# A change to a kernel

A Trainium2 kernel in raw Bass. Each change is traced through the code before it is run; then its result is given, and at the end why.

## The inputs

From the reference program:

~~~python
kernel_name = 'mk_conv_seq_d2_conv_nchw512_r2_a267be'
~~~

The reference program's inputs, by name, type and shape:

~~~text
x: float32 [8, 256, 32, 32]
L0_conv_gamma: float32 [256]
L0_conv_beta: float32 [256]
L0_conv_w_qkv: float32 [768, 256]
L0_conv_b_qkv: float32 [768]
L0_conv_w_proj: float32 [256, 256]
L0_conv_b_proj: float32 [256]
L1_conv_gn_w: float32 [256]
L1_conv_gn_b: float32 [256]
L1_conv_qkv_w: float32 [768, 256]
L1_conv_proj_w: float32 [256, 256]
L1_conv_proj_b: float32 [256]
~~~

## The kernel

This version passes the check below.

~~~python
from contextlib import ExitStack
import numpy as np
import concourse.bass as bass
from concourse import mybir
F32 = mybir.dt.float32
F32R = mybir.dt.float32r
ALU = mybir.AluOpType
ACT = mybir.ActivationFunctionType
AX = mybir.AxisListType
LAYERS, B, C, S = 2, 8, 256, 1024
HEADS, GROUPS = 8, 32
EPS = 1e-5
HD = C // HEADS
SCALE = float(HD) ** -0.5
P = 128
CT = C // P
HG = HEADS // CT
NT = S // P
HALF = 512
NH = S // HALF
BLOCKS = LAYERS * B
SLOTS = BLOCKS * CT
UNITS = NH * NT * HG
KROWS = 3 * HD
MROW = KROWS
POOLED = 7
POOLED_END = (6, 6, 4)
QUARTERS = 2 * NH
STAGE_DMAS = 2 * 3
ROW_DMAS = 16 * (NT // NH)
RING = 3
TILES = 6
MAX_GROUP = HG * NH
LEAD = 8
AHEAD = NT * HG + LEAD
LATER = 1
PV_AT = 3
PV_TILES = 2
DENSE_AT = (6, 9)
SUMS_AT = 19
SUMS_AT_END = 11
ROWS_AT = 7
START_PARTS = (0, 2, 1, 3)
V_AT, QK_AT = (1, 3, 5, 7), (1, 3)
V_OUT_AFTER, LOW_AFTER = (3, 5), (7, 11, 15, 19)
BUSY = 3, 12
STATS_AT = (37, 39, 42, 44)
GN_AT = 6
NORMALISE_AT = (13, 17, 25, 29)
LOOP_FROM, LOOP_SLOTS = 1, 4
LOOPS = (SLOTS - 4) // LOOP_SLOTS
HALVES = NH * SLOTS
END = HALVES - len(POOLED_END)
def pooled_in(half):
    return POOLED if half < END else POOLED_END[half - END]
def added(half, k):
    return sum(pooled_in(h) - 1 for h in range(half)) + k
def summed_at(half):
    hf = half % NH
    return half // NH + hf, (SUMS_AT if half < END else SUMS_AT_END) + (1 - hf) * UNITS // NH
class Slot:
    def __init__(self, n, j, phase):
        self.n, self.j = n, j
        self.g = phase % 2
        self.qk = phase % 2
        self.v = (phase // 2) % 2
        self.phase = phase
def plain(n):
    return Slot(n, n // 2, n % 4)
def looped(i, k):
    return Slot(LOOP_SLOTS * i + LOOP_FROM + k, 2 * i + (LOOP_FROM + k) // 2, (LOOP_FROM + k) % 4)
def write_slots(slot):
    for n in range(SLOTS):
        slot(plain(n), first=n == 0, has_next=n + 1 < SLOTS, has_second=n + 2 < SLOTS, has_third=n + 3 < SLOTS)
def max_unit_at(n, u):
    w = AHEAD + u
    return (n, w) if w < UNITS else (n + 1, w - UNITS)
def row_at(slot_n, u):
    e = (AHEAD + u) // MAX_GROUP
    return NT * slot_n + e
def max_ring():
    order = [("max", w) for w in range(AHEAD)]
    for n in range(SLOTS):
        for u in range(UNITS):
            w = UNITS * n + AHEAD + u
            if w < UNITS * SLOTS:
                order.append(("max", w))
            order += [("sums", half) for half in range(max(0, NH * n - 1), NH * n + NH) if summed_at(half) == (n, u)]
    order.append(("sums", HALVES - 1))
    return order
MAX_RING = max_ring()
MAX_PLACE = {use: place for place, use in enumerate(MAX_RING)}
def maxima_to(w):
    return w + 1 - AHEAD
def rows_to(row):
    return row + 1 - AHEAD // MAX_GROUP
def dense_at(u, later=0):
    v = u - later - DENSE_AT[0]
    step, part = divmod(v, 2 * HG)
    if part not in (0, DENSE_AT[1] - DENSE_AT[0]):
        return None, None
    return step, int(part > 0)
def attention_layers(nc, x, w_qkv, w_proj, pars, bias_v, bias_proj, group_in, out):
    nc.disable_value_cache = True
    ctx = ExitStack()
    with ctx:
        def sb(name, shape, dt=F32):
            return ctx.enter_context(nc.sbuf_tensor(name, shape, dt))
        def bank(name):
            return ctx.enter_context(nc.psum_tensor(name, [P, HALF], F32))
        def sem(name):
            return ctx.enter_context(nc.semaphore(name))
        between = nc.dram_tensor("between", [B, CT, P, S], F32).ap()
        wq = sb("wq", [P, CT, 3 * C])
        wp = sb("wp", [P, CT, C])
        bv = sb("bv", [P, HALF])
        par = sb("par", [P, 2, 8])
        bp = sb("bp", [P, CT])
        group = sb("group", [P, P])
        ones = sb("ones", [P, HD])
        eps = sb("eps", [P, CT])
        neg_half = sb("neg_half", [P, CT])
        xn = [sb(f"xn{b}", [P, CT, S]) for b in range(2)]
        stats = sb("stats", [P, CT, NH, 6])
        mv = sb("mv", [P, CT, QUARTERS, 2])
        sq4 = sb("sq4", [P, CT, QUARTERS])
        channel_mv = sb("channel_mv", [P, CT, 2])
        inv_count = sb("inv_count", [P, CT, QUARTERS])
        sq = sb("sq", [P, CT])
        gm = sb("gm", [P, CT, 2])
        var = sb("var", [P, CT])
        rstd = sb("rstd", [P, CT])
        gn_a = sb("gn_a", [P, CT])
        gn_c = sb("gn_c", [P, CT])
        stage = {w: sb("stage_" + w, [P, S], F32R) for w in ("qh", "ql", "kh", "kl")}
        qs = [sb(f"qs{b}", [P, HG, S], F32R) for b in range(2)]
        ks = [sb(f"ks{b}", [P, HG, S], F32R) for b in range(2)]
        v = [sb(f"v{b}", [P, NT, C]) for b in range(2)]
        pt = [sb(f"pt{b}", [P, HG, HALF]) for b in range(TILES)]
        acc = [sb(f"acc{b}", [P, HG, HALF]) for b in range(NH)]
        raw_max = sb("raw_max", [P, 2, NT // NH, NH])
        neg_max = sb("neg_max", [P, HG, NT // NH], F32R)
        raw = sb("raw", [P, HALF])
        turned = sb("turned", [P, HALF])
        rden = sb("rden", [P, HALF // HD])
        att = sb("att", [P, CT, S])
        res = sb("res", [P, CT * NH, HALF])
        ps_s = ctx.enter_context(nc.psum_tensor("ps_s", [P, 2 * RING * HALF], F32))
        def score_bank(b):
            return ps_s[:, b * HALF:(b + 1) * HALF]
        ps_m = [score_bank(b) for b in range(RING)]
        ps_t = [score_bank(b) for b in (4, 5, 3)]
        ps_v = bank("ps_v")
        ps_d = bank("ps_d")
        loaded = sem("constants_loaded")
        weights = sem("weights_loaded")
        wproj_loaded = sem("wproj_loaded")
        x_loaded = sem("x_loaded")
        res_loaded = sem("res_loaded")
        stored = sem("stored")
        staged = [sem(f"staged_head{h}") for h in range(HG)]
        constants_set = sem("constants_set")
        ones_row_set = sem("ones_row_set")
        bn_done = sem("bn_done")
        mv_done = sem("mv_done")
        mv_summed = sem("mv_summed")
        gm_ready = sem("gm_ready")
        gm_done = sem("gm_done")
        gn_step = sem("gn_step")
        xn_done = sem("xn_done")
        qk_ready = sem("qk_ready")
        qkh_done = sem("qkh_done")
        qkl_done = sem("qkl_done")
        v_ready = sem("v_ready")
        v_done = sem("v_done")
        proj_ready = sem("proj_ready")
        proj_done = sem("proj_done")
        sm_ready = sem("sm_ready")
        max_done = sem("max_done")
        wide_done = sem("wide_done")
        neg_done = sem("neg_done")
        row_loaded = [sem(f"row_loaded_head{h}") for h in range(HG)]
        st_ready = sem("st_ready")
        exp_done = sem("exp_done")
        pv_done = sem("pv_done")
        pool_added = sem("pool_added")
        last_tile_added = sem("last_tile_added")
        sum_ready = sem("sum_ready")
        raw_done = sem("raw_done")
        divide_step = sem("divide_step")
        norm_done = sem("norm_done")
        start_banks = [ps_d] + ps_m
        last_bank = ps_m[(MAX_PLACE["sums", HALVES - 1] + 1) % RING]
        def tile_of(half, t):
            return pt[(NT * half + t) % TILES]
        block = ctx.enter_context(nc.Block())
        @block.sync
        def _(sp):
            def load_block(layer, src, image, parity):
                for ct in range(CT):
                    sp.dma_start(xn[parity][:, ct, :], src[image, ct]).then_inc(x_loaded, 16)
                sp.dma_start(par[:, parity, :], pars[layer]).then_inc(x_loaded, 16)
            def load_weights(layer):
                sp.dma_start(wq[:, :, :], w_qkv[layer]).then_inc(weights, 16)
                sp.dma_start(bv[:, :], bias_v[layer]).then_inc(weights, 16)
            def load_residual(layer, src, image):
                for ct in range(CT):
                    sp.dma_start(res[:, NH * ct:NH * ct + NH, :],
                                 src[image, ct].rearrange("p (h s) -> p h s", h=NH)).then_inc(res_loaded, 16)
                sp.dma_start(bp[:, :], bias_proj[layer]).then_inc(res_loaded, 16)
            def store_piece(dst, j, image, piece):
                sp.wait_ge(proj_done, CT * NH * j + piece + 1)
                h, ct = piece // CT, piece % CT
                sp.dma_start(dst[image, ct][:, h * HALF:(h + 1) * HALF],
                             res[:, NH * ct + h, :]).then_inc(stored, 16)
            def stage_head(n, b, h):
                if h == 0:
                    sp.wait_ge(qkl_done, 4 * n + 4)
                for dst, parts in ((ks[b], ("kh", "kl", "kh")), (qs[b], ("qh", "qh", "ql"))):
                    for r, part in enumerate(parts):
                        sp.dma_start(dst[HD * r:HD * (r + 1), h, :].bitcast(F32),
                                     stage[part][HD * h:HD * (h + 1), :].bitcast(F32)).then_inc(staged[h], 16)
            def load_row(row, b, e):
                hf, h = e // HG, e % HG
                if row < AHEAD // MAX_GROUP:
                    sp.wait_ge(wide_done, NT // NH * (row + 1))
                else:
                    sp.wait_ge(neg_done, rows_to(row))
                for t in range(NT // NH):
                    c = hf * HALF + t * P
                    sp.dma_start(qs[b][MROW:MROW + 1, h, c:c + P].bitcast(F32), neg_max[:, h, t:t + 1].bitcast(F32),
                                 allow_slow_non_contiguous=True).then_inc(row_loaded[h], 16)
            def slot_row(s, u, has_next=True):
                e = row_at(0, u)
                if e < NT:
                    load_row(row_at(s.n, u), s.qk, e)
                elif has_next:
                    load_row(row_at(s.n, u), 1 - s.qk, e - NT)
            load_block(0, x, 0, 0)
            sp.dma_start(group[:, :], group_in).then_inc(loaded, 16)
            load_weights(0)
            sp.wait_ge(x_loaded, 48)
            load_block(0, x, 1, 1)
            sp.dma_start(wp[:, :, :], w_proj[0]).then_inc(wproj_loaded, 16)
            def stage_queries(h):
                for r, part in enumerate(("qh", "qh", "ql")):
                    sp.dma_start(qs[0][HD * r:HD * (r + 1), h, :].bitcast(F32),
                                 stage[part][HD * h:HD * (h + 1), :].bitcast(F32)).then_inc(staged[h], 16)
            def stage_keys(h, rows):
                for r in rows:
                    part = ("kh", "kl", "kh")[r]
                    sp.dma_start(ks[0][HD * r:HD * (r + 1), h, :].bitcast(F32),
                                 stage[part][HD * h:HD * (h + 1), :].bitcast(F32)).then_inc(staged[h], 16)
            sp.wait_ge(qkl_done, NH)
            stage_queries(0)
            sp.wait_ge(qkl_done, 2 * NH)
            stage_keys(0, (0, 1))
            stage_queries(1)
            stage_queries(2)
            stage_queries(3)
            stage_keys(3, (0, 1, 2))
            for e in range(AHEAD // MAX_GROUP):
                load_row(e, 0, e)
            def slot(s, next_layer=None, dsrc=None, ddst=None, done_layer=None, has_next=True):
                if has_next and not (isinstance(s.n, int) and s.n == 0):
                    sp.wait_ge(st_ready, UNITS * s.n)
                for u in range(0, UNITS, MAX_GROUP):
                    if has_next and u < HG * MAX_GROUP:
                        stage_head(s.n + 1, 1 - s.qk, u // MAX_GROUP)
                    slot_row(s, u + ROWS_AT, has_next)
                    piece = u // MAX_GROUP
                    if s.g == 1 and piece == LOAD_AT and next_layer is not None:
                        sp.wait_ge(qkl_done, 4 * (2 * s.j + 2))
                        load_block(next_layer, x if next_layer == 0 else between, s.j + 2 - B * next_layer, s.v)
                    if s.g == 1 and piece == RESIDUAL_AT:
                        if not (isinstance(s.j, int) and s.j == 0):
                            sp.wait_ge(stored, 16 * CT * NH * s.j)
                        load_residual(done_layer, dsrc, s.j - B * done_layer)
                    if s.g == 0 and ddst is not None and piece < CT * NH:
                        store_piece(ddst, s.j - 1, s.j - 1 - B * done_layer, piece)
            def body(i, next_layer, done_layer):
                dsrc, ddst = (x, between) if done_layer == 0 else (between, out)
                for k in range(LOOP_SLOTS):
                    s = looped(i, k)
                    if isinstance(i, int) and s.n == 2 * B - 2:
                        sp.wait_ge(qk_ready, 4 * 2 * B)
                        sp.wait_ge(v_done, 4 * B)
                        load_weights(1)
                    slot(s, next_layer, dsrc, ddst, done_layer)
                    if isinstance(i, int) and s.g == 0 and s.j == B:
                        sp.dma_start(wp[:, :, :], w_proj[1]).then_inc(wproj_loaded, 16)
            slot(plain(0))
            turn = B // 2 - 1
            body(0, 0, 0)
            for i in range(1, turn):
                body(i, 0, 0)
            body(turn, 1, 0)
            for i in range(turn + 1, LOOPS):
                body(i, 1, 1)
            for n in range(LOOP_FROM + LOOPS * LOOP_SLOTS, SLOTS):
                slot(plain(n), None, between, out, 1, n + 1 < SLOTS)
            for piece in range(CT * NH):
                store_piece(out, BLOCKS - 1, B - 1, piece)
            sp.wait_ge(stored, 16 * CT * NH * BLOCKS)
        @block.tensor
        def _(pe):
            def scores_t(s, u, has_third):
                hf, t, h = u // (NT * HG), u // HG % NT, u % HG
                if UNITS * s.n + u >= RING:
                    pe.wait_ge(exp_done, UNITS * s.n + u - RING + 1)
                else:
                    pe.wait_ge(wide_done, AHEAD // 2 - (0 if u == 2 else 2))
                if t == 0:
                    pe.wait_ge(row_loaded[h], ROW_DMAS * (NH * s.n + hf + 1))
                pe.matmul(ps_t[(UNITS * s.n + u) % RING][:, :], ks[s.qk][0:KROWS + 1, h, t * P:(t + 1) * P],
                          qs[s.qk][0:KROWS + 1, h, hf * HALF:(hf + 1) * HALF],
                          start=True, stop=True).then_inc(st_ready, 1)
            def max_bank_free(place):
                if place >= RING:
                    kind, number = MAX_RING[place - RING]
                    if kind == "max" and number < AHEAD:
                        pe.wait_ge(wide_done, number // 2 + 1)
                    elif kind == "max":
                        pe.wait_ge(max_done, maxima_to(number))
                    else:
                        pe.wait_ge(norm_done, number + 1)
            def scores_for_max(slot_n, slot_qk, u):
                n, w = max_unit_at(slot_n, u)
                b = slot_qk if w >= AHEAD else 1 - slot_qk
                hf, h, t, kf = w // (NT * HG), w // MAX_GROUP % HG, w // NH % (NT // NH), w % NH
                if w % MAX_GROUP == 0 and hf == 0:
                    pe.wait_ge(staged[h], 16 * STAGE_DMAS * (n + 1))
                place = MAX_PLACE["max", UNITS * n + w]
                max_bank_free(place)
                c = hf * HALF + t * P
                pe.matmul(ps_m[place % RING][:, :], qs[b][0:KROWS, h, c:c + P],
                          ks[b][0:KROWS, h, kf * HALF:(kf + 1) * HALF],
                          start=True, stop=True).then_inc(sm_ready, 1)
            def weighted_values(s, hf, t):
                half = NH * s.n + hf
                pe.wait_ge(exp_done, HG * (NT * half + t + 1))
                if t == 0:
                    if isinstance(half, int) and half == 0:
                        pe.wait_ge(qkl_done, 4 + 3)
                    else:
                        pe.wait_ge(raw_done, half)
                    if hf == 0:
                        pe.wait_ge(v_done, 4 * s.j + 4)
                        if s.g == 0 and 0 < s.n < SLOTS - 2:
                            pe.wait_ge(gm_done, s.j + 2)
                for h in range(HG):
                    c = (s.g * HG + h) * HD
                    mm = pe.matmul(ps_v[HD * h:HD * (h + 1), :], v[s.v][:, t, c:c + HD],
                                   tile_of(half, t)[:, h, :], start=(t == 0), stop=(t == NT - 1))
                mm.then_inc(pv_done, 1)
            def sums(half, tiles, first=True, last=True):
                place = MAX_PLACE["sums", half]
                if first:
                    max_bank_free(place)
                for k, t in enumerate(tiles):
                    if t == ALL_BUT_LAST:
                        pe.wait_ge(last_tile_added, 16 * (half + 1))
                    elif t == POOLED_TILES:
                        pe.wait_ge(pool_added, added(half, pooled_in(half) - 1))
                    else:
                        pe.wait_ge(exp_done, HG * (NT * half + t + 1))
                    tile = acc[half % NH] if t < 0 else tile_of(half, t)
                    for h in range(HG):
                        mm = pe.matmul(ps_m[place % RING][HD * h:HD * (h + 1), :], ones[:, :], tile[:, h, :],
                                       start=first and k == 0, stop=last and k == len(tiles) - 1)
                if last:
                    mm.then_inc(sum_ready, 1)
            def project_qk(g, parity, r, kt, bank=ps_d):
                which, hf = r // NH, r % NH
                c = which * C + g * P
                mm = pe.matmul(bank[:, :], wq[:, kt, c:c + P], xn[parity][:, kt, hf * HALF:(hf + 1) * HALF],
                               start=(kt == 0), stop=(kt == CT - 1))
                if kt == CT - 1:
                    mm.then_inc(qk_ready, 1)
            def project_v(parity, r, t, bank=ps_d):
                for kt in range(CT):
                    mm = pe.matmul(bank[:, t * C:(t + 1) * C], xn[parity][:, kt, (2 * r + t) * P:(2 * r + t + 1) * P],
                                   wq[:, kt, 2 * C:3 * C], start=(kt == 0), stop=(kt == CT - 1))
                if t == 1:
                    mm.then_inc(v_ready, 1)
            def project_out(piece, kt, bank=ps_d):
                hf, ct = piece // CT, piece % CT
                mm = pe.matmul(bank[:, :], wp[:, kt, ct * P:(ct + 1) * P],
                               att[:, kt, hf * HALF:(hf + 1) * HALF], start=(kt == 0), stop=(kt == CT - 1))
                if kt == CT - 1:
                    mm.then_inc(proj_ready, 1)
            def group_stats(j, bank):
                pe.wait_ge(mv_summed, j + 1)
                mm = pe.matmul(bank[:, 0:2 * CT], group[:, :], channel_mv[:, :, :], start=True, stop=True)
                mm.then_inc(gm_ready, 1)
            def dense(s, u, first, has_next, has_second):
                step, part = dense_at(u)
                if step is None:
                    return
                if step < 0:
                    if has_next and not first:
                        project_qk(1 - s.g, s.v if s.g == 0 else 1 - s.v, 3, part)
                    return
                r = step % 4
                if step < 4:
                    if s.g == 0 and not first:
                        if part == 0:
                            if r == 0:
                                pe.wait_ge(qkl_done, 4 * (s.n + 1) + 4)
                            else:
                                pe.wait_ge(proj_done, 4 * (s.j - 1) + r)
                            pe.wait_ge(norm_done, NH * s.n - 1 + r // CT)
                            if r == 0 and s.j == B + 1:
                                pe.wait_ge(wproj_loaded, 32)
                        project_out(r, part)
                    if s.g == 1 and has_second:
                        if part == 0:
                            if r == 0:
                                pe.wait_ge(qkl_done, 4 * (s.n + 1) + 4)
                            else:
                                pe.wait_ge(v_done, 4 * (s.j + 1) + r)
                        project_v(1 - s.v, r, part)
                elif has_second:
                    if part == 0:
                        if r:
                            pe.wait_ge(qkl_done, 4 * (s.n + 2) + r)
                        elif s.g == 1:
                            pe.wait_ge(v_done, 4 * (s.j + 1) + 4)
                        else:
                            pe.wait_ge(xn_done, CT * NH * (s.j + 2))
                            if s.n == 2 * B - 2:
                                pe.wait_ge(weights, 64)
                            if not first:
                                pe.wait_ge(proj_done, 4 * s.j)
                    project_qk(s.g, 1 - s.v, r, part)
                elif not has_next and LAST_OUT <= step < LAST_OUT + CT:
                    piece = step - LAST_OUT
                    if part == 0:
                        pe.wait_ge(proj_done, 4 * s.j + piece)
                        pe.wait_ge(norm_done, NH * s.n + 1)
                    project_out(piece, part)
            def slot(s, first=False, has_next=True, has_second=True, has_third=True):
                prev = None if first else Slot(s.n - 1, s.j - (1 - s.g), (s.phase + 3) % 4)
                for u in range(UNITS):
                    scores_t(s, u, has_third)
                    dense(s, u, first, has_next, has_second)
                    if s.g == 0 and has_second and not first and u == GN_AT:
                        pe.wait_ge(raw_done, NH * s.n)
                        group_stats(s.j + 1, ps_v)
                    if has_next or AHEAD + u < UNITS:
                        scores_for_max(s.n, s.qk, u)
                    for half in range(max(0, NH * s.n - 1), NH * s.n + 1):
                        if summed_at(half) == (s.n, u):
                            if half < END:
                                sums(half, (ALL_BUT_LAST,))
                            else:
                                sums(half, (*range(pooled_in(half), NT), POOLED_TILES))
                    if not has_next and u == LAST_SUMS_AT:
                        sums(HALVES - 1, (*range(POOLED_END[-1], NT - 2), POOLED_TILES), last=False)
                    if u % (PV_TILES * HG) == PV_AT:
                        for done in range(u // HG - PV_TILES, u // HG):
                            if done >= 0:
                                weighted_values(s, done // NT, done % NT)
                            elif not first:
                                weighted_values(prev, NH - 1, NT + done)
                    if not has_next and u == LAST_KT0_AT:
                        pe.wait_ge(proj_done, 4 * (BLOCKS - 1) + CT)
                        pe.wait_ge(norm_done, HALVES - 2)
                        project_out(CT, 0)
                    if not has_next and u == LAST_KT0_AT + 1:
                        max_bank_free(MAX_PLACE["sums", HALVES - 1] + 1)
                        project_out(CT + 1, 0, last_bank)
            def keep_busy(count):
                for _ in range(count):
                    pe.matmul(ps_t[0][:, 0:P], group[:, :], group[:, :], start=True, stop=True)
            START_BANKS = (ps_v, ps_d)
            def scores_for_wide_max(w, last=True):
                h, t, kf = w // MAX_GROUP, w // NH % (NT // NH), w % NH
                if w % MAX_GROUP == 0:
                    pe.wait_ge(staged[h % HG], 16 * STAGE_DMAS)
                if w % 2 == 0 and w >= 2 * RING:
                    pe.wait_ge(wide_done, w // 2 - RING + 1)
                hf, h = h // HG, h % HG
                c = hf * HALF + t * P
                mm = pe.matmul(score_bank(w % (2 * RING)), qs[0][0:KROWS, h, c:c + P],
                               ks[0][0:KROWS, h, kf * HALF:(kf + 1) * HALF], start=True, stop=True)
                if last:
                    mm.then_inc(sm_ready, 1)
            pe.wait_ge(loaded, 16)
            keep_busy(BUSY[0])
            group_stats(0, ps_v)
            keep_busy(BUSY[1])
            pe.wait_ge(weights, 32)
            pe.wait_ge(wproj_loaded, 16)
            for r in range(4):
                if r < NH:
                    pe.wait_ge(xn_done, CT * (r + 1))
                for kt in range(CT):
                    project_qk(0, 0, r, kt, start_banks[r])
                if r == 1:
                    pe.wait_ge(gm_done, 1)
                    group_stats(1, ps_v)
            for r, bank in enumerate(START_BANKS):
                if r == 0:
                    pe.wait_ge(gm_done, 2)
                else:
                    pe.wait_ge(qkl_done, 1)
                for t in range(2):
                    project_v(0, r, t, bank)
            for w in range(AHEAD):
                group_of, place = divmod(w, MAX_GROUP)
                if w >= MAX_GROUP and place not in QK_AT:
                    scores_for_wide_max(w, last=False)
                scores_for_wide_max(w)
                if group_of == 0 and place in V_AT:
                    r, t = 2 + V_AT.index(place) // 2, V_AT.index(place) % 2
                    if t == 0:
                        pe.wait_ge(v_done, r - 1)
                    project_v(0, r, t, START_BANKS[r % 2])
                if group_of >= 1 and place in QK_AT:
                    r, kt = group_of - 1, QK_AT.index(place)
                    if kt == 0:
                        if r < 2:
                            pe.wait_ge(v_done, 3 + r)
                        else:
                            pe.wait_ge(qkl_done, 4 + r - 1)
                    project_qk(1, 0, r, kt, START_BANKS[r % 2])
            pe.wait_ge(ones_row_set, 2)
            write_slots(slot)
            last = plain(SLOTS - 1)
            for t in range(NT - PV_TILES, NT):
                sums(HALVES - 1, (t,), first=False, last=t == NT - 1)
                weighted_values(last, NH - 1, t)
            pe.wait_ge(norm_done, HALVES)
            project_out(CT, 1)
            project_out(CT + 1, 1, last_bank)
        @block.scalar
        def _(act):
            def exp(s, u):
                half_of, t, h = u // (NT * HG), u // HG % NT, u % HG
                half = NH * s.n + half_of
                before = NT * half + t - TILES
                if h == 0 and before >= 0:
                    act.wait_ge(pv_done, before + 1)
                    old, k = divmod(before, NT)
                    if k < pooled_in(old):
                        act.wait_ge(pool_added, added(old, max(1, k)))
                    elif old < END:
                        act.wait_ge(last_tile_added, 16 * (old + 1))
                    else:
                        act.wait_ge(sum_ready, old + 1)
                act.wait_ge(st_ready, UNITS * s.n + u + 1)
                act.activation(tile_of(half, t)[:, h, :], ps_t[(UNITS * s.n + u) % RING][:, :], ACT.Exp, scale=SCALE).then_inc(exp_done, 1)
            def values_out(half):
                act.wait_ge(pv_done, NT * half + NT)
                if not (isinstance(half, int) and half == 0):
                    act.wait_ge(norm_done, half)
                act.activation(raw[:, :], ps_v[:, :], ACT.Identity).then_inc(raw_done, 1)
            def qk_high(n, g, parity, r, bank=ps_d):
                which, hf = r // NH, r % NH
                if r == 0 and not (isinstance(n, int) and n == 0):
                    for h in range(HG):
                        act.wait_ge(staged[h], 16 * STAGE_DMAS * n)
                act.wait_ge(qk_ready, 4 * n + r + 1)
                dst = stage["qh" if which == 0 else "kh"]
                act.activation(dst[:, hf * HALF:(hf + 1) * HALF], bank[:, :], ACT.Identity,
                               bias=par[:, parity, 4 + 2 * which + g:5 + 2 * which + g]).then_inc(qkh_done, 1)
            def group_stats_out(j, bank):
                act.wait_ge(gm_ready, j + 1)
                act.activation(gm[:, :, :], bank[:, 0:2 * CT].rearrange("p (c k) -> p c k", c=CT),
                               ACT.Identity).then_inc(gm_done, 1)
            def normalise(j, parity, part):
                ct, cols = part // NH, slice(part % NH * HALF, (part % NH + 1) * HALF)
                act.wait_ge(gn_step, GN_STEPS * (j + 1))
                act.activation(xn[parity][:, ct, cols], xn[parity][:, ct, cols], ACT.Identity,
                               scale=gn_a[:, ct:ct + 1], bias=gn_c[:, ct:ct + 1]).then_inc(xn_done, 1)
            def slot(s, first=False, has_next=True, has_second=True, has_third=True):
                for u in range(UNITS):
                    exp(s, u)
                    if u == PV_AT + LATER and not first:
                        values_out(NH * s.n - 1)
                    if u == PV_AT + LATER + UNITS // NH:
                        values_out(NH * s.n)
                    if s.g == 0 and has_second and not first and u == GN_AT + LATER:
                        group_stats_out(s.j + 1, ps_v)
                    if s.g == 0 and has_second and not first and u in NORMALISE_AT:
                        normalise(s.j + 1, 1 - s.v, NORMALISE_AT.index(u))
                    step, part = dense_at(u, LATER)
                    if part == 1 and step < 0 and has_next and not first:
                        qk_high(s.n + 1, 1 - s.g, s.v if s.g == 0 else 1 - s.v, 3)
                    if part == 1 and step >= 4 and has_second:
                        qk_high(s.n + 2, s.g, 1 - s.v, step - 4)
            group_stats_out(0, ps_v)
            for part in START_PARTS:
                normalise(0, 0, part)
            for r in range(4):
                qk_high(0, 0, 0, r, start_banks[r])
                if r == 1:
                    group_stats_out(1, ps_v)
            act.wait_ge(qkl_done, 2 * NH)
            for h, rows in ((0, (2,)), (1, (0, 1, 2)), (2, (0, 1, 2))):
                for r in rows:
                    part = ("kh", "kl", "kh")[r]
                    act.dma_start(ks[0][HD * r:HD * (r + 1), h, :].bitcast(F32),
                                  stage[part][HD * h:HD * (h + 1), :].bitcast(F32)).then_inc(staged[h], 16)
            for r in range(4):
                qk_high(1, 1, 0, r, ps_v if r % 2 == 0 else ps_d)
                normalise(1, 1, r)
            write_slots(slot)
            values_out(NH * SLOTS - 1)
        @block.vector
        def _(dve):
            def max_unit(slot_n, u):
                n, w = max_unit_at(slot_n, u)
                e, t, kf = w // MAX_GROUP, w // NH % (NT // NH), w % NH
                dve.wait_ge(sm_ready, UNITS * n + w + 1)
                if w % MAX_GROUP == 0 and rows_to(NT * n + e - 2) > 0:
                    dve.wait_ge(neg_done, rows_to(NT * n + e - 2))
                dve.tensor_reduce(raw_max[:, e % 2, t, kf:kf + 1], ps_m[MAX_PLACE["max", UNITS * n + w] % RING][:, :],
                                  AX.X, ALU.max)\
                   .then_inc(max_done, 1)
                if w % MAX_GROUP == MAX_GROUP - 1:
                    dve.wait_ge(max_done, maxima_to(UNITS * n + w))
                    if not (isinstance(n, int) and NT * n + e < HG):
                        dve.wait_ge(row_loaded[e % HG], ROW_DMAS * (NH * n + e // HG))
                    dve.tensor_reduce(neg_max[:, e % HG, :], raw_max[:, e % 2, :, :], AX.X, ALU.max,
                                      negate=True).then_inc(neg_done, 1)
            def wide_max(p):
                e, t = divmod(p, NT // NH)
                dve.wait_ge(sm_ready, 2 * p + 2)
                if t == 0 and e >= HG:
                    dve.wait_ge(row_loaded[e % HG], ROW_DMAS)
                b = 2 * p % (2 * RING)
                dve.tensor_reduce(neg_max[:, e % HG, t:t + 1], ps_s[:, b * HALF:(b + 2) * HALF], AX.X, ALU.max,
                                  negate=True).then_inc(wide_done, 1)
            def qk_low(n, g, parity, r, bank=ps_d):
                which, hf = r // NH, r % NH
                cols = slice(hf * HALF, (hf + 1) * HALF)
                hi, lo = (stage["qh"], stage["ql"]) if which == 0 else (stage["kh"], stage["kl"])
                dve.wait_ge(qkh_done, 4 * n + r + 1)
                dve.scalar_tensor_tensor(out=lo[:, cols], in0=bank[:, :],
                                         scalar=par[:, parity, 4 + 2 * which + g:5 + 2 * which + g],
                                         in1=hi[:, cols].bitcast(F32), op0=ALU.add,
                                         op1=ALU.subtract).then_inc(qkl_done, 1)
            def v_out(j, parity, r, bank=ps_d):
                dve.wait_ge(v_ready, 4 * j + r + 1)
                if r == 0 and j == B:
                    dve.wait_ge(weights, 64)
                dve.tensor_tensor(v[parity][:, 2 * r:2 * r + 2, :], bank[:, :].rearrange("p (t c) -> p t c", t=2),
                                  bv[:, :].rearrange("p (t c) -> p t c", t=2), ALU.add).then_inc(v_done, 1)
            def channel_stats(j, parity, part):
                ct, hf = part // NH, part % NH
                if part == 0:
                    dve.wait_ge(x_loaded, 48 * (j + 1))
                dve.bn_stats(stats[:, ct, hf, :], xn[parity][:, ct, hf * HALF:(hf + 1) * HALF]).then_inc(bn_done, 1)
            def add_quarters(j):
                dve.wait_ge(mv_done, MV_STEPS * (j + 1))
                dve.tensor_reduce(channel_mv[:, :, :], mv[:, :, :, :].rearrange("p c q k -> p c k q"),
                                  AX.X, ALU.add).then_inc(mv_summed, 1)
            def divide(half, g, hf):
                bank = MAX_PLACE["sums", half] % RING
                dve.wait_ge(sum_ready, half + 1)
                dve.transpose(turned[:, :], ps_m[bank][:, :]).then_inc(divide_step, 1)
                dve.wait_ge(divide_step, 3 * half + 1)
                dve.reciprocal(rden[:, :], turned[:, 0:HALF:HD]).then_inc(divide_step, 1)
                dve.wait_ge(divide_step, 3 * half + 2)
                dve.transpose(ps_m[bank][:, :], rden[:, :].unsqueeze(2).to_broadcast([P, HALF // HD, HD]))\
                   .then_inc(divide_step, 1)
                dve.wait_ge(raw_done, half + 1)
                dve.wait_ge(divide_step, 3 * half + 3)
                dve.tensor_tensor(att[:, g, hf * HALF:(hf + 1) * HALF], raw[:, :], ps_m[bank][:, :],
                                  ALU.mult).then_inc(norm_done, 1)
            def project_out(j, piece, bank=ps_d):
                hf, ct = piece // CT, piece % CT
                if piece == 0:
                    dve.wait_ge(res_loaded, 48 * (j + 1))
                dve.wait_ge(proj_ready, 4 * j + piece + 1)
                r = res[:, NH * ct + hf, :]
                dve.scalar_tensor_tensor(out=r, in0=bank[:, :], scalar=bp[:, ct:ct + 1], in1=r,
                                         op0=ALU.add, op1=ALU.add).then_inc(proj_done, 1)
            def slot(s, first=False, has_next=True, has_second=True, has_third=True):
                for u in range(UNITS):
                    step, part = dense_at(u, LATER)
                    if part == 1 and 0 <= step < 4:
                        if s.g == 0 and not first:
                            project_out(s.j - 1, step)
                        if s.g == 1 and has_second:
                            v_out(s.j + 1, 1 - s.v, step)
                    if part == 1 and not has_next and LAST_OUT <= step < LAST_OUT + CT:
                        project_out(s.j, step - LAST_OUT)
                    step, part = dense_at(u, 2 * LATER)
                    if part == 1 and step < 0 and has_next and not first:
                        qk_low(s.n + 1, 1 - s.g, s.v if s.g == 0 else 1 - s.v, 3)
                    if part == 1 and step >= 4 and has_second:
                        qk_low(s.n + 2, s.g, 1 - s.v, step - 4)
                    if has_next or AHEAD + u < UNITS:
                        max_unit(s.n, u)
                    for half in range(max(0, NH * s.n - 1), NH * s.n + 1):
                        if summed_at(half) == (s.n, u):
                            if half % NH == 0 and s.g == 0 and not first:
                                dve.wait_ge(proj_ready, 4 * s.j)
                            divide(half, half // NH % CT, half % NH)
                    if s.g == 1 and has_third and u in STATS_AT:
                        channel_stats(s.j + 2, s.v, STATS_AT.index(u))
                    if s.g == 1 and has_third and u == QUARTERS_AT:
                        add_quarters(s.j + 2)
            for part in range(CT * NH):
                channel_stats(0, 0, part)
            add_quarters(0)
            for part in range(CT * NH):
                channel_stats(1, 1, part)
            add_quarters(1)
            for r in range(4):
                qk_low(0, 0, 0, r, start_banks[r])
            dve.wait_ge(weights, 32)
            v_out(0, 0, 0, ps_v)
            v_out(0, 0, 1, ps_d)
            for p in range(AHEAD // 2):
                wide_max(p)
                for r, after in enumerate(V_OUT_AFTER):
                    if p == after:
                        v_out(0, 0, r + 2, ps_v if r % 2 == 0 else ps_d)
                for r, after in enumerate(LOW_AFTER):
                    if p == after:
                        qk_low(1, 1, 0, r, ps_v if r % 2 == 0 else ps_d)
            write_slots(slot)
            divide(HALVES - 1, 1, NH - 1)
            project_out(BLOCKS - 1, CT)
            project_out(BLOCKS - 1, CT + 1, last_bank)
        @block.gpsimd
        def _(pool):
            def mean_square(j):
                pool.wait_ge(bn_done, CT * NH * (j + 1))
                parts = stats[:, :, :, :].rearrange("p c h (o k) -> p c (h o) k", o=2)
                mean, m2 = parts[:, :, :, 1], parts[:, :, :, 2]
                pool.tensor_tensor(sq4[:, :, :], mean, mean, ALU.mult).then_inc(mv_done, 1)
                pool.tensor_tensor(mv[:, :, :, 1], m2, inv_count[:, :, :], ALU.mult).then_inc(mv_done, 1)
                pool.tensor_copy(mv[:, :, :, 0], mean).then_inc(mv_done, 1)
                pool.wait_ge(mv_done, MV_STEPS * j + 3)
                pool.tensor_tensor(mv[:, :, :, 1], mv[:, :, :, 1], sq4[:, :, :], ALU.add).then_inc(mv_done, 1)
            def scale_and_shift(j, parity):
                pool.wait_ge(gm_done, j + 1)
                step = [0]
                def then(ins):
                    ins.then_inc(gn_step, 1)
                    step[0] += 1
                    pool.wait_ge(gn_step, GN_STEPS * j + step[0])
                then(pool.tensor_tensor(sq[:, :], gm[:, :, 0], gm[:, :, 0], ALU.mult))
                then(pool.tensor_tensor(var[:, :], gm[:, :, 1], sq[:, :], ALU.subtract))
                then(pool.tensor_tensor(var[:, :], var[:, :], eps[:, :], ALU.add))
                then(pool.tensor_tensor(rstd[:, :], var[:, :], neg_half[:, :], ALU.pow))
                then(pool.tensor_tensor(gn_a[:, :], rstd[:, :], par[:, parity, 0:2], ALU.mult))
                then(pool.tensor_tensor(sq[:, :], gm[:, :, 0], gn_a[:, :], ALU.mult))
                then(pool.tensor_tensor(gn_c[:, :], par[:, parity, 2:4], sq[:, :], ALU.subtract))
            def add(half, hf, t):
                pool.wait_ge(exp_done, HG * (NT * half + t + 1))
                if t == 1:
                    if not (isinstance(half, int) and half < NH):
                        pool.wait_ge(sum_ready, half - 1)
                    a = tile_of(half, 0)
                else:
                    pool.wait_ge(pool_added, added(half, t - 1))
                    a = acc[hf]
                pool.tensor_tensor(acc[hf][:, :, :], a[:, :, :], tile_of(half, t)[:, :, :], ALU.add).then_inc(pool_added, 1)
            def add_last_tile(half, hf):
                pool.wait_ge(exp_done, HG * (NT * half + NT))
                pool.wait_ge(pool_added, added(half, POOLED - 1))
                pool.dma_start(acc[hf][:, :, :], tile_of(half, POOLED)[:, :, :], accum_op=ALU.add).then_inc(last_tile_added, 16)
            def slot(s, first=False, has_next=True, has_second=True, has_third=True):
                if s.g == 0 and has_second and not first:
                    scale_and_shift(s.j + 1, 1 - s.v)
                for hf in range(NH):
                    for t in range(1, pooled_in(NH * s.n + hf)):
                        add(NH * s.n + hf, hf, t)
                        if s.g == 1 and has_third and hf == 1 and t == 3:
                            mean_square(s.j + 2)
                    if NH * s.n + hf < END:
                        add_last_tile(NH * s.n + hf, hf)
            for tile, value in ((ones, 1.0), (neg_half, -0.5), (eps, EPS)):
                pool.memset(tile[:, :], value).then_inc(constants_set, 1)
            pool.memset(inv_count[:, :, :], QUARTERS / S).then_inc(constants_set, 1)
            pool.wait_ge(constants_set, 4)
            mean_square(0)
            scale_and_shift(0, 0)
            mean_square(1)
            scale_and_shift(1, 1)
            for b in range(2):
                pool.memset(ks[b][MROW:MROW + 1, :, :].bitcast(F32), 1.0).then_inc(ones_row_set, 1)
                pool.wait_ge(ones_row_set, b + 1)
            write_slots(slot)
MV_STEPS = 4
GN_STEPS = 7
LAST_OUT = 5
LOAD_AT, RESIDUAL_AT = 2, 4
QUARTERS_AT = 60
LAST_SUMS_AT = 59
LAST_KT0_AT = 60
POOLED_TILES, ALL_BUT_LAST = -1, -2
_OUT = (B, C, 32, 32)
def kernel(x, L0_conv_gamma, L0_conv_beta, L0_conv_w_qkv, L0_conv_b_qkv, L0_conv_w_proj, L0_conv_b_proj,
           L1_conv_gn_w, L1_conv_gn_b, L1_conv_qkv_w, L1_conv_proj_w, L1_conv_proj_b):
    import concourse.bacc as bacc
    from concourse.bass_utils import run_bass_kernel_spmd
    def tiles(a):
        return np.ascontiguousarray(a.reshape(CT, P, -1).transpose(1, 0, 2))
    def qkv(w):
        return tiles(w.reshape(HEADS, 3, HD, C).transpose(3, 1, 0, 2).reshape(C, 3 * C))
    def columns(a):
        return a.reshape(CT, P).T
    no_bias = np.zeros(3 * C, np.float32)
    biases = [np.asarray(b).reshape(HEADS, 3, HD).transpose(1, 0, 2).reshape(3, C)
              for b in (L0_conv_b_qkv, no_bias)]
    norms = [(L0_conv_gamma, L0_conv_beta), (L1_conv_gn_w, L1_conv_gn_b)]
    arrays = {
        "x_dram": np.ascontiguousarray(np.asarray(x).reshape(B, CT, P, S)),
        "w_qkv_dram": np.stack([qkv(np.asarray(w)) for w in (L0_conv_w_qkv, L1_conv_qkv_w)]),
        "w_proj_dram": np.stack([tiles(np.asarray(w).T) for w in (L0_conv_w_proj, L1_conv_proj_w)]),
        "pars_dram": np.stack([np.concatenate([columns(np.asarray(a)) for a in (g, b, bias[0], bias[1])], axis=1)
                               for (g, b), bias in zip(norms, biases)]),
        "bias_v_dram": np.stack([np.ascontiguousarray(np.broadcast_to(np.tile(bias[2], HALF // C), (P, HALF)))
                                 for bias in biases]),
        "bias_proj_dram": np.stack([np.ascontiguousarray(columns(np.asarray(b)))
                                    for b in (L0_conv_b_proj, L1_conv_proj_b)]),
        "group_dram": np.kron(np.eye(P * GROUPS // C), np.full((C // GROUPS,) * 2, GROUPS / C / QUARTERS)).astype(np.float32),
    }
    nc = bacc.Bacc("TRN2", target_bir_lowering=False, num_devices=1)
    args = [nc.dram_tensor(name, a.shape, F32, kind="ExternalInput").ap() for name, a in arrays.items()]
    out = nc.dram_tensor("out_dram", [B, CT, P, S], F32, kind="ExternalOutput").ap()
    attention_layers(nc, *args, out)
    r = run_bass_kernel_spmd(nc, [arrays], core_ids=[0])
    return r.results[0]["out_dram"].reshape(_OUT)
~~~

## The check

Each version is built for the chip and then run in the instruction-level simulator with its race detector on. The run must end, and the outputs must be finite and agree with the reference within bounds. A version can fail by a data race, a semaphore race, a deadlock, NaN or inf, wrong values, a read of memory that it has not written, or a refusal by the build. The simulator fills memory that was never written with NaN and refuses most reads of bytes that still belong to an earlier tile.

## Change 1, to the kernel above

~~~diff
--- before.py
+++ after.py
@@ -34,11 +34,12 @@
 LEAD = 8
 AHEAD = NT * HG + LEAD
 LATER = 1
-PV_AT = 3
-PV_TILES = 2
-DENSE_AT = (6, 9)
-SUMS_AT = 19
-SUMS_AT_END = 11
+PV_BLOCKS = {2: (-3, -2, -1), 12: (0, 1), 22: (2, 3, 4)}
+LAST_TILES = 3
+VALUES_OUT_AT = 3
+DENSE_AT = ((6, 9), (16, 20), (25, 26), (30, 31))
+SUMS_AT = 22
+SUMS_AT_END = 12
 ROWS_AT = 7
 START_PARTS = (0, 2, 1, 3)
 V_AT, QK_AT = (1, 3, 5, 7), (1, 3)
@@ -46,7 +47,7 @@
 BUSY = 3, 12
 STATS_AT = (37, 39, 42, 44)
 GN_AT = 6
-NORMALISE_AT = (13, 17, 25, 29)
+NORMALISE_AT = (14, 18, 25, 29)
 LOOP_FROM, LOOP_SLOTS = 1, 4
 LOOPS = (SLOTS - 4) // LOOP_SLOTS
 HALVES = NH * SLOTS
@@ -95,11 +96,11 @@
 def rows_to(row):
     return row + 1 - AHEAD // MAX_GROUP
 def dense_at(u, later=0):
-    v = u - later - DENSE_AT[0]
-    step, part = divmod(v, 2 * HG)
-    if part not in (0, DENSE_AT[1] - DENSE_AT[0]):
-        return None, None
-    return step, int(part > 0)
+    half, v = divmod(u - later, UNITS // NH)
+    for k, places in enumerate(DENSE_AT):
+        if v in places:
+            return len(DENSE_AT) * half + k, places.index(v)
+    return None, None
 def attention_layers(nc, x, w_qkv, w_proj, pars, bias_v, bias_proj, group_in, out):
     nc.disable_value_cache = True
     ctx = ExitStack()
@@ -456,13 +457,13 @@
                             else:
                                 sums(half, (*range(pooled_in(half), NT), POOLED_TILES))
                     if not has_next and u == LAST_SUMS_AT:
-                        sums(HALVES - 1, (*range(POOLED_END[-1], NT - 2), POOLED_TILES), last=False)
-                    if u % (PV_TILES * HG) == PV_AT:
-                        for done in range(u // HG - PV_TILES, u // HG):
-                            if done >= 0:
-                                weighted_values(s, done // NT, done % NT)
-                            elif not first:
-                                weighted_values(prev, NH - 1, NT + done)
+                        sums(HALVES - 1, (*range(POOLED_END[-1], NT - LAST_TILES), POOLED_TILES), last=False)
+                    for tile in PV_BLOCKS.get(u % (UNITS // NH), ()):
+                        done = u // (UNITS // NH) * NT + tile
+                        if done >= 0:
+                            weighted_values(s, done // NT, done % NT)
+                        elif not first:
+                            weighted_values(prev, NH - 1, NT + done)
                     if not has_next and u == LAST_KT0_AT:
                         pe.wait_ge(proj_done, 4 * (BLOCKS - 1) + CT)
                         pe.wait_ge(norm_done, HALVES - 2)
@@ -528,7 +529,7 @@
             pe.wait_ge(ones_row_set, 2)
             write_slots(slot)
             last = plain(SLOTS - 1)
-            for t in range(NT - PV_TILES, NT):
+            for t in range(NT - LAST_TILES, NT):
                 sums(HALVES - 1, (t,), first=False, last=t == NT - 1)
                 weighted_values(last, NH - 1, t)
             pe.wait_ge(norm_done, HALVES)
@@ -577,9 +578,9 @@
             def slot(s, first=False, has_next=True, has_second=True, has_third=True):
                 for u in range(UNITS):
                     exp(s, u)
-                    if u == PV_AT + LATER and not first:
+                    if u == VALUES_OUT_AT and not first:
                         values_out(NH * s.n - 1)
-                    if u == PV_AT + LATER + UNITS // NH:
+                    if u == VALUES_OUT_AT + UNITS // NH:
                         values_out(NH * s.n)
                     if s.g == 0 and has_second and not first and u == GN_AT + LATER:
                         group_stats_out(s.j + 1, ps_v)
@@ -793,8 +794,8 @@
 LAST_OUT = 5
 LOAD_AT, RESIDUAL_AT = 2, 4
 QUARTERS_AT = 60
-LAST_SUMS_AT = 59
-LAST_KT0_AT = 60
+LAST_SUMS_AT = 62
+LAST_KT0_AT = 62
 POOLED_TILES, ALL_BUT_LAST = -1, -2
 _OUT = (B, C, 32, 32)
 def kernel(x, L0_conv_gamma, L0_conv_beta, L0_conv_w_qkv, L0_conv_b_qkv, L0_conv_w_proj, L0_conv_b_proj,
~~~

### Trace

**Step 1. The diff in order.**
- Constants: `PV_AT`, `PV_TILES` become `PV_BLOCKS`, `LAST_TILES = 3`, `VALUES_OUT_AT = 3`. `DENSE_AT` becomes four (part 0, part 1) places per half. `SUMS_AT` goes 19 to 22 and `SUMS_AT_END` 11 to 12. This touches `ps_v`, `ps_d`, the `ps_m` ring, `pv_done`, `raw_done`, `norm_done`.
- `NORMALISE_AT` moves two places by one.
- `dense_at` is rewritten as a table lookup for PE, ACT and DVE.
- PE slot: last-half `sums` range, and PV issue by block.
- PE tail: three tiles instead of two.
- ACT: `values_out` at u = 3 and 35.
- `LAST_SUMS_AT` and `LAST_KT0_AT` both become 62.

**Step 2. Names and the table.** The removed names have no printed use left. UNITS is 64, so each half has 32 units. `dense_at(u)` gives steps 0..3 at 6/9, 16/20, 25/26, 30/31 and steps 4..7 at 38/41, 48/52, 57/58, 62/63. A miss returns `None, None`. PE tests `step is None` first, and the other engines test `part == 1` first, so None is never compared.

**Step 3. The step that crosses the slot edge.** Step 7 used to be split: part 0 at 62, part 1 at u = 1 of the next slot through `step < 0`. Does anything now run twice or never?
- PE with later 0 never sees a negative argument, and both parts run at 62 and 63.
- ACT with later 1 at u = 0 computes divmod(-1, 32) = (-1, 31), giving step -1, part 1: `qk_high(s.n + 1, ..., 3)`.
- DVE with later 2 gets (-2) at u = 0, which is part 0, and (-1) at u = 1, which is `qk_low(s.n + 1, ..., 3)`.

Step 7 needs `has_second` of slot n-1, i.e. n+1 < 32, which equals `has_next` of slot n. `not first` fits too. Each of `qk_ready`, `qkh_done` and `qkl_done` still rises four per slot.

**Step 4. `ps_d` turnover.** Each reuse has a printed wait.
- g = 0: step 0 waits `qkl_done, 4 * (s.n + 1) + 4`, issued by DVE at u = 1, while PE is at 6. Steps 1..3 wait `proj_done`, with DVE copies at 10, 21, 27, 32.
- g = 1: the same with `v_done`.
- Steps 5..7 at PE 48, 57, 62 wait `qkl_done`. DVE issues those at 43, 54, 60, behind ACT at 42, 53, 59. In DVE iteration 54 the `qk_low` precedes `divide`, and in iteration 60 it precedes `add_quarters`, so neither can close a cycle with PE.
- Step 4 in g = 0 waits `proj_done, 4 * s.j`, met by DVE at 32.

Slot 0 skips that last wait. Its step 4 is still at 38, waiting `xn_done` 8, and PE has waited on many `max_done` counts that DVE issues after prologue `qk_low(1, ..., 3)`. No bank conflict follows.

**Step 5. PV blocks and tile slots.** At local 2 tiles 5, 6, 7 of the previous half run; at 12 tiles 0, 1; at 22 tiles 2, 3, 4. In slot 0, u = 2 is skipped by `elif not first`; u = 34 gives `done` = 5, 6, 7; u = 44 gives 8, 9, i.e. half 1 tiles 0, 1. Each tile is issued once and in order.

Could six tiles be too few with blocks of three? The exp of local tile t waits `pv_done` for tile t-6, and PE itself blocks on that exp at unit 4t+3.
- t = 0, 1, 2 need old tiles 2, 3, 4: issued at old local 22.
- t = 3, 4, 5 need old 5, 6, 7: issued at local 2, needed by PE unit 15 at the earliest.
- t = 6, 7 need tiles 0, 1: issued at 12, needed at 27.

On the other side, block 2 needs 32 exps, all with scores issued; block 12 needs 8 and block 22 needs 20. No cycle.

**Step 6. `ps_v` sharing.** `values_out` on ACT at u = 3 waits `pv_done, NT * half + NT`, which PE completes at 2. `group_stats` at u = 6 waits `raw_done, NH * s.n`, then ACT copies at 7. PV tile 0 at u = 12 waits `raw_done` and, in hf 0, `gm_done, s.j + 2` for exactly the slots 0 < n < 30 that run it. `group_stats` clears written bits, per the Trainium skill's PSUM page, but it falls between tile 7 at u = 2 and tile 0 with `start` at u = 12. Half 0 instead waits `qkl_done` 7, the read of `ps_v` by prologue r = 2. Closed by `pe.wait_ge(gm_done, s.j + 2)`.

**Step 7. Sums, ring and divide.** `MAX_RING` is rebuilt from `summed_at`: even halves at u = 54, odd at 22 of the next slot. PE issues max then sums, and DVE does `max_unit` then `divide`, the ring's order. PE at u = 25 waits `norm_done` for the bank. DVE `divide` needs `sum_ready` (PE 22) and `raw_done` (ACT 3). `values_out` wants `norm_done, half`, whose divide sat at local 22 of the half before. Project_out step 2 at 25 waits `norm_done` 2n, also that divide. DVE's overwrite of `att` at u = 54 waits `proj_ready, 4 * s.j`, incremented at PE 31. Pool's first add of half h waits `sum_ready, half - 1`, met one half earlier. The last-tile DMA add is still waited through `last_tile_added` by sums and by the exp at local 20.

**Step 8. Normalise and SP.** `normalise` at 14, 18, 25, 29 waits `gn_step`, fed by `gm_done` at ACT 7; PE reads at 38 behind `xn_done`. SP's `store_piece` 2 and 3 wait for DVE 27 and 32. Rows 5, 6, 7 are loaded in pieces 0..2 before the store of piece 2, and PE wants row 7 at u = 35. `qk_high` at 42 waits the staging of all heads, issued by piece 3 before its store. The layer-1 weight load waits `qk_ready` 64, now reached at slot 13 u = 63, and slot 14 step 4 waits `weights, 64`.

**Step 9. The last slot.** END = 61. Half 61 is summed at u = 12, half 62 at 44. Exps of units 16 and 20 need `sum_ready` 62, and units 48 and 52 need 63: both issued earlier. Pieces 0, 1 run at 48/52 and 57/58 behind `norm_done` 63; DVE finishes at 53 and 59.

At u = 62 `sums(63)` takes tile 4 and `acc`; the tail takes 5, 6, 7, so all eight tiles are counted once, with pooled 0..3. PV ran 2, 3, 4 at u = 54, so the tail's 5, 6, 7 complete it. `project_out(CT, 0)` at 62 waits `proj_done` 62, and step 7 emits nothing there since it is not below 7. At 63 `last_bank` is the bank of the last max, waited by `max_bank_free`. Both accumulations have a bank to themselves until kt = 1.

**Step 10. Weighing.** No fault was found. The riskiest new access is the PV block at u = 12 writing `ps_v` after `group_stats`, closed by the `raw_done` and `gm_done` waits. Next is the moved step 7, closed by divmod(-1, 32) landing on place 31. The forecast is a pass, with some residue for a long interleaved schedule.

Verdict before the run: it passes the check (chance of passing: 90 in 100).

### Result

The version passed the check.

## Why change 1 passed

A near version deadlocked:

~~~text
DeadlockException: Deadlock detected!
simulate(): machine quiescent with 28 timeline(s) still parked — deadlock:
  core 0 I-14906: parked on SemWait { wait: SyncWait { sync_type: semaphore, id: 135, ant_name: Some("exp_done"), wait_mode: sem_ge_imm, wait_value: Some(2001), wait_reg: None }, receive_overhead_ns: 29 }
  core 0 I-20884: parked on SemWait { wait: SyncWait { sync_type: semaphore, id: 139, ant_name: Some("sum_ready"), wait_mode: sem_ge_imm, wait_value: Some(62), wait_reg: None }, receive_overhead_ns: 4 }
[cut]
~~~

From that version to this one:

~~~diff
--- before.py
+++ after.py
@@ -40,5 +40,5 @@
 DENSE_AT = ((6, 9), (16, 20), (25, 26), (30, 31))
 SUMS_AT = 22
-SUMS_AT_END = 22
+SUMS_AT_END = 12
 ROWS_AT = 7
 START_PARTS = (0, 2, 1, 3)
@@ -458,5 +458,5 @@
                                 sums(half, (*range(pooled_in(half), NT), POOLED_TILES))
                     if not has_next and u == LAST_SUMS_AT:
-                        sums(HALVES - 1, (*range(POOLED_END[-1], NT - 2), POOLED_TILES), last=False)
+                        sums(HALVES - 1, (*range(POOLED_END[-1], NT - LAST_TILES), POOLED_TILES), last=False)
                     for tile in PV_BLOCKS.get(u % (UNITS // NH), ()):
                         done = u // (UNITS // NH) * NT + tile
@@ -792,5 +792,5 @@
 MV_STEPS = 4
 GN_STEPS = 7
-LAST_OUT = 6
+LAST_OUT = 5
 LOAD_AT, RESIDUAL_AT = 2, 4
 QUARTERS_AT = 60
~~~

The tightest place is tile reuse in the last slot. `END` is 61, so where it reuses a tile of half 61 or later ACT's `exp` has no `last_tile_added` to wait for. It reads `act.wait_ge(sum_ready, old + 1)`. Unit 16 of slot 31 is tile 4 of half 62. There `before` = 8·62 + 4 − 6 = 494, so `old` = 61, `k` = 6, and the wait is for `sum_ready` 62. Only `sums(61)` gives that increment, and `summed_at` places it at slot 31, u = `SUMS_AT_END`.

PE's `scores_t` at u waits for the exp of u − 3. At u = 19 that is 1984 + 19 − 3 + 1 = 2001.

In the near version `SUMS_AT_END = 22`. PE stops at u = 19 on `exp_done` 2001, and the sums lie behind it in program order. The message shows exactly `exp_done` 2001 and `sum_ready` 62. It does not name engines: the first is PE by its value, and the second is ACT's exp. Pool's first add of half 63 and DVE's `divide(61)` wait for the same `sum_ready` value, but neither is reached: Pool needs `exp_done` 2004 first, and DVE needs the maximum that PE issues at u = 19.

`SUMS_AT_END = 12` issues the sums first. Ordinary halves may sum at 22, since their exp waits for `last_tile_added`, which the Pool queue's DMA gives without PE's sums.

The rule comes from the code: an in-order engine must issue a signal before it blocks on work that needs it.

On a chip. No chip run of this version is shown, and a pass in the simulator leaves that open.

The trace in hindsight. The forecast was right. Step 9 decided it: it put `sums(61)` at u = 12, ahead of the units 16 and 20 that need `sum_ready` 62, though it did not spell out PE's block at u = 19. The result settles steps 5 and 7 on slots and ring order for the simulator.

The near version's other differences were not reached (not run). With `LAST_OUT = 6`, piece 1 would end at PE u = 63 while PE waits at 62 for `proj_done` 62. With `NT - 2`, tile 5 would be summed twice. Step 9's figures of 57/58 and tile 4 alone rule out both here.

To carry over. When a summing or projection step is moved within an in-order PE stream, check the last slot apart, where other waits apply: the step's signal must be issued before the first PE unit whose own wait depends, through ACT, on that signal.
